# A change to a kernel

A Trainium2 kernel in raw Bass. Each change is traced through the code before it is run; then its result is given, and at the end why.

## The reference

~~~python
import numpy as np
import jax
import jax.numpy as jnp
def _softmax(x, axis=-1):
    return jax.nn.softmax(x, axis=axis)
def _gelu(x):
    return jax.nn.gelu(x, approximate=True)
def _silu(x):
    return jax.nn.silu(x)
def _sigmoid(x):
    return jax.nn.sigmoid(x)
def _layernorm(x, axis=-1, eps=1e-05):
    m = jnp.mean(x, axis=axis, keepdims=True)
    v = jnp.var(x, axis=axis, keepdims=True)
    return (x - m) / jnp.sqrt(v + eps)
def _scatter_add(tgt, idx, src, axis=0):
    return tgt.at[idx].add(src)
def _segment_sum(src, seg, n):
    return jax.ops.segment_sum(src, seg, n)
kernel_name = 'mk_seq_postln_d1_jaxref_r8_e421c1'
def setup_inputs(seed: int=0):
    np.random.seed(seed)
    _w = jnp.asarray
    def _L0_attn_setup():
        import jax, jax.numpy as jnp
        import numpy as np
        NEG_INF = -1e+30
        def rotary_pos_emb(x):
            B, T, H, D = x.shape
            exponents = (jnp.arange(0, D, 2)[:D // 2] // D).astype(jnp.float32)
            freqs = 1.0 / jnp.power(jnp.float32(1000.0), exponents)
            theta = jnp.arange(T, dtype=jnp.float32)[:, None] * freqs[None, :]
            cos = jnp.cos(theta)[None, :, None, :]
            sin = jnp.sin(theta)[None, :, None, :]
            xr = x.astype(jnp.float32).reshape(B, T, H, D // 2, 2)
            x0, x1 = (xr[..., 0], xr[..., 1])
            out = jnp.stack([x0 * cos - x1 * sin, x0 * sin + x1 * cos], axis=-1)
            return out.reshape(B, T, H, D).astype(x.dtype)
        def attention_fwd(x, wq, wk, wv, wo, n_heads=32):
            B, T, C = x.shape
            hd = C // n_heads
            xq = (x @ wq.T).reshape(B, T, n_heads, hd)
            xk = (x @ wk.T).reshape(B, T, n_heads, hd)
            xv = (x @ wv.T).reshape(B, T, n_heads, hd)
            xq = rotary_pos_emb(xq)
            xk = rotary_pos_emb(xk)
            scale = hd ** (-0.5)
            scores = jnp.einsum('bqhd,bkhd->bhqk', xq, xk) * scale
            causal = jnp.tril(jnp.ones((T, T), dtype=bool))
            scores = jnp.where(causal[None, None], scores, NEG_INF)
            probs = jax.nn.softmax(scores.astype(jnp.float32), axis=-1).astype(xq.dtype)
            out = jnp.einsum('bhqk,bkhd->bqhd', probs, xv).reshape(B, T, C)
            return out @ wo.T
        key = jax.random.key(seed)
        ks = jax.random.split(key, 5)
        B, T, C = (2, 256, 512)
        s = 0.02
        return {'x': jax.random.normal(ks[0], (B, T, C), jnp.float32), 'wq': jax.random.normal(ks[1], (C, C), jnp.float32) * s, 'wk': jax.random.normal(ks[2], (C, C), jnp.float32) * s, 'wv': jax.random.normal(ks[3], (C, C), jnp.float32) * s, 'wo': jax.random.normal(ks[4], (C, C), jnp.float32) * s}
    _L0_attn_in = _L0_attn_setup()
    def _L0_ffn_setup():
        import jax, jax.numpy as jnp
        import numpy as np
        HIDDEN = 512
        INTER = 1376
        def _ternary_quantize(w):
            scale = jnp.mean(jnp.abs(w))
            return jnp.clip(jnp.round(w / scale), -1.0, 1.0) * scale
        key = jax.random.key(seed)
        kx, kg, ku, kd = jax.random.split(key, 4)
        x = jax.random.normal(kx, (2, 256, HIDDEN), dtype=jnp.float32)
        w_gate = _ternary_quantize(jax.random.normal(kg, (INTER, HIDDEN), dtype=jnp.float32) * 0.02)
        w_up = _ternary_quantize(jax.random.normal(ku, (INTER, HIDDEN), dtype=jnp.float32) * 0.02)
        w_down = _ternary_quantize(jax.random.normal(kd, (HIDDEN, INTER), dtype=jnp.float32) * 0.02)
        return {'x': x, 'w_gate': w_gate, 'w_up': w_up, 'w_down': w_down}
    _L0_ffn_in = _L0_ffn_setup()
    _d = {'L0_attn_x': _L0_attn_in['x'], 'L0_attn_wq': _L0_attn_in['wq'], 'L0_attn_wk': _L0_attn_in['wk'], 'L0_attn_wv': _L0_attn_in['wv'], 'L0_attn_wo': _L0_attn_in['wo'], 'L0_ffn_w_gate': _L0_ffn_in['w_gate'], 'L0_ffn_w_up': _L0_ffn_in['w_up'], 'L0_ffn_w_down': _L0_ffn_in['w_down']}
    _x0 = _d['L0_attn_x']
    _d['L0_attn_x'] = jax.random.normal(jax.random.fold_in(jax.random.key(seed), 1), (4, 256, 512), dtype=_x0.dtype)
    del _x0
    return _d
def reference(L0_attn_x, L0_attn_wq, L0_attn_wk, L0_attn_wv, L0_attn_wo, L0_ffn_w_gate, L0_ffn_w_up, L0_ffn_w_down):
    def _L0_attn_ref(x, wq, wk, wv, wo):
        import jax, jax.numpy as jnp
        import numpy as np
        NEG_INF = -1e+30
        def rotary_pos_emb(x):
            B, T, H, D = x.shape
            exponents = (jnp.arange(0, D, 2)[:D // 2] // D).astype(jnp.float32)
            freqs = 1.0 / jnp.power(jnp.float32(1000.0), exponents)
            theta = jnp.arange(T, dtype=jnp.float32)[:, None] * freqs[None, :]
            cos = jnp.cos(theta)[None, :, None, :]
            sin = jnp.sin(theta)[None, :, None, :]
            xr = x.astype(jnp.float32).reshape(B, T, H, D // 2, 2)
            x0, x1 = (xr[..., 0], xr[..., 1])
            out = jnp.stack([x0 * cos - x1 * sin, x0 * sin + x1 * cos], axis=-1)
            return out.reshape(B, T, H, D).astype(x.dtype)
        def attention_fwd(x, wq, wk, wv, wo, n_heads=32):
            B, T, C = x.shape
            hd = C // n_heads
            xq = (x @ wq.T).reshape(B, T, n_heads, hd)
            xk = (x @ wk.T).reshape(B, T, n_heads, hd)
            xv = (x @ wv.T).reshape(B, T, n_heads, hd)
            xq = rotary_pos_emb(xq)
            xk = rotary_pos_emb(xk)
            scale = hd ** (-0.5)
            scores = jnp.einsum('bqhd,bkhd->bhqk', xq, xk) * scale
            causal = jnp.tril(jnp.ones((T, T), dtype=bool))
            scores = jnp.where(causal[None, None], scores, NEG_INF)
            probs = jax.nn.softmax(scores.astype(jnp.float32), axis=-1).astype(xq.dtype)
            out = jnp.einsum('bhqk,bkhd->bqhd', probs, xv).reshape(B, T, C)
            return out @ wo.T
        return attention_fwd(x, wq, wk, wv, wo)
    def _L0_ffn_ref(x, w_gate, w_up, w_down):
        import jax, jax.numpy as jnp
        import numpy as np
        HIDDEN = 512
        INTER = 1376
        def _ternary_quantize(w):
            scale = jnp.mean(jnp.abs(w))
            return jnp.clip(jnp.round(w / scale), -1.0, 1.0) * scale
        xf = x.astype(jnp.float32) / 128.0
        gate = jnp.einsum('bsh,ih->bsi', xf, w_gate)
        up = jnp.einsum('bsh,ih->bsi', xf, w_up)
        inter = jax.nn.silu(gate) * up
        inter_q = jnp.trunc(jnp.clip(inter * 128.0, -128.0, 127.0)).astype(jnp.int8)
        down = jnp.einsum('bsi,hi->bsh', inter_q.astype(jnp.float32), w_down)
        out = jnp.trunc(jnp.clip(down * 128.0, -128.0, 127.0)).astype(jnp.int8)
        return out
    x = L0_attn_x
    x = _layernorm(x + _L0_attn_ref(x, L0_attn_wq, L0_attn_wk, L0_attn_wv, L0_attn_wo), axis=-1)
    x = _layernorm(x + _L0_ffn_ref(x, L0_ffn_w_gate, L0_ffn_w_up, L0_ffn_w_down), axis=-1)
    return x
_drawn_inputs = setup_inputs
def setup_inputs(seed=0):
    import zlib
    import numpy as np
    out = dict(_drawn_inputs(seed))
    spreads = {}
    factors = {'L0_attn_wq': 8.0, 'L0_attn_wk': 7.902}
    for name, (base, spread) in spreads.items():
        noise = np.random.default_rng([zlib.crc32(name.encode()), seed]).standard_normal(out[name].shape)
        drawn = base * np.exp(spread * noise) if base else spread * noise
        out[name] = jnp.asarray(drawn.astype(out[name].dtype))
    for name, factor in factors.items():
        out[name] = (out[name] * factor).astype(out[name].dtype)
    return out
~~~

## The kernel

This version passes the check below. Parts that the changes do not touch are left out, as marked.

~~~python
import concourse.bass as bass
from concourse import mybir
from contextlib import ExitStack
F32 = mybir.dt.float32
F32R = mybir.dt.float32r
BF16 = mybir.dt.bfloat16
ALU = mybir.AluOpType
ACT = mybir.ActivationFunctionType
P = 128
B, T, C, H, D = 4, 256, 512, 32, 16
INTER = 1376
NI = -(-INTER // P)
NT = T // P
NTT = B * NT
NC = C // P
SW = 3 * P
BIG = 1.0e30
HUGE = 3.0e38
SLOT = 8 * D
SROWS = 6 * D
QPAIR = 2
OCT = 8
PAIRS = H // QPAIR
OCTS = H // OCT
NP = B * PAIRS
NO = B * OCTS
NQ = NP // 2
MCOLS = 72
MROWS = SROWS + 2 * OCT
Q_AT = (slice(0, 3), slice(3, 6, 2), slice(4, 5))
K_AT = (slice(2, 5), slice(1, 6, 4), slice(0, 1))
PIECE1, PIECE2 = 2, 5
QUARTER = 0.25
TO_HALVES = 2.0 ** 23 - 512
TO_WHOLES = 1024 - QUARTER
FROM_WHOLES = -(2.0 ** 23 + 512)
EPS = 1e-5
HALF = 512
NHALF = B * T // HALF
K_ID = 0
K_MASK = K_ID + P
K_ROT = K_MASK + 2 * P
K_HALF = K_ROT + 4 * NT
NK = K_HALF + 1
LAG_ST, LAG_PV, LAG_M = 7, 10, 5
STEPS = NP + LAG_PV - 1
R_PTS = 10
DENSE = [("proj", m, 0, (0, 1, 4, 5, 0, 1)[m], -1, 0) for m in range(6)] + [("proj", t, 1, 6 + t, -1, 0) for t in range(NT)]
for b in range(B):
    g = b * PAIRS
    if b:
        DENSE += [("outp", 1, b - 2, 1, g - 1, 2)] if b > 1 else []
    if b == 0:
        DENSE += [("proj", m, 1, m % 2, at, n) for m, at, n in ((2, 1, 3), (3, 4, 3), (4, 7, 4), (5, 11, 4))]
# ... lines 55 to 66 left out
PIECE_STEPS = (2, 3, 6, 10)
HALF1_STEPS = ({0: [0, 1], 1: [2, 3]}, {1: [0], 2: [1], 3: [2], 4: [3]})
SECOND_Q = (2, 3)
GU_STEPS = (3 * PAIRS - 1, 3 * PAIRS + 1, 3 * PAIRS + 8, 3 * PAIRS + 12)
EARLY = 2
DOWN = [(t, 0, C) for t in range(NTT - 1)] + [(NTT - 1, 0, C // 2), (NTT - 1, C // 2, C)]
def chunks(item):
    return NC if item[0] in ("proj", "outp", "gate", "up") else 1
def ended(g):
    return [i for i in DENSE if i[5] and i[4] + i[5] - 1 == g]
def split_at(g):
    return [b * OCTS + c for b in range(B) for c in range(OCTS) if (b + 1) * PAIRS + PIECE_STEPS[c] == g]
UNITS = [(0, c, 1) for c in range(NC)] + [(w, c, 2) for w in (1, 2, 3) for c in range(0, NC, 2)]
def layer(nc, xT, x, wqkvo, wgu, wd, consts, out):
    ctx = ExitStack()
    with ctx:
        def sb(name, shape, dt, where=ctx):
            return where.enter_context(nc.sbuf_tensor(name, shape, dt))
        K = sb("K", [P, NK], F32)
        ident = K[:, K_ID:K_ID + P]
        Y03 = sb("Y03", [P, 4 * C], F32)
        XH, XR, XL = [None] * 2, [None] * 2, [None] * 2
# ... lines 89 to 96 left out
        def weights(w):
            return ((WQH[:, 0, :, :], WQL[:, 0, :, :]), (WQH[:, 1, :, :], WQL[:, 1, :, :]), (WVH, WVL), (WOH, WOL))[w]
        def y_tile(t):
            return (Y03, Y47)[t // 4][:, (t % 4) * C:(t % 4 + 1) * C]
        ph1 = ctx.enter_context(ExitStack())
        WQH = sb("WQH", [P, 2, NC, C], F32R, ph1)
        WQL = sb("WQL", [P, 2, NC, C], F32R, ph1)
        WVH = sb("WVH", [P, NC, C], F32R, ph1)
        WVL = sb("WVL", [P, NC, C], F32R, ph1)
# ... lines 106 to 110 left out
        RQ = sb("RQ", [P, 4, C], F32, ph1)
        QS = sb("QS", [P, 2, NT, H // 2 * P], BF16, ph1)
        QT = [sb(f"QT{o}", [P, 2, OCT, T], BF16, ph1) for o in range(OCTS)]
        with ExitStack() as ph0:
            w_raw = sb("w_raw", [P, 4, NC, C], F32, ph0)
        PTS = sb("PTS", [P, R_PTS, SW], F32, ph1)
        ON = sb("ON", [P, NC, T], F32, ph1)
        OH = sb("OH", [P, NC, T], F32R, ph1)
        OL = sb("OL", [P, NC, T], F32R, ph1)
        OTT = sb("OTT", [P, 2, T], F32, ph1)
        OPK = sb("OPK", [P, T], F32, ph1)
        SM = sb("SM", [P, 3, SW], BF16, ph1)
        MT = sb("MT", [P, 2, T], BF16, ph1)
        V = sb("V", [P, 2, NT, H, 2 * D], F32, ph1)
        WOH = sb("WOH", [P, NC, C], F32R, ph1)
        WOL = sb("WOL", [P, NC, C], F32R, ph1)
        RES = sb("RES", [P, NT, C], F32, ph1)
        MP = sb("MP", [P, 2, NT, MCOLS], BF16, ph1)
        nb = sb("nb", [P, 2, NT, OCT], F32, ph1)
        identb = sb("identb", [P, NT, P], BF16, ph1)
        maskb = sb("maskb", [P, NT, P], BF16, ph1)
        rden = sb("rden", [P, 2, T // 32], F32, ph1)
        mv = sb("mv", [P, NT, 8], F32, ph1)
        st = sb("st", [P, NT, 6], F32, ph1)
        ph1.close()
        with ExitStack() as ph3:
            d_a = sb("d_a", [P, 2, C], F32, ph3)
            d_s = sb("d_s", [P, 2, C], F32, ph3)
            d_n = sb("d_n", [P, 2, 2, C], F32, ph3)
            z = sb("z", [P, 2, C], F32, ph3)
            o = sb("o", [P, 2, C], F32, ph3)
        NS = 4
        GH = sb("GH", [P, NS, 2 * NC * P], F32R)
        GL = sb("GL", [P, NS, 2 * NC * P], F32R)
        YH = [sb("YH0", [P, NC, HALF], F32R)]
        YL = [sb("YL0", [P, NC, HALF], F32R)]
# ... lines 147 to 156 left out
        IQ = sb("IQ", [P, NI * B * T], F32R)
        DH = sb("DH", [P, NI, C], F32R)
        DL = sb("DL", [P, NI, C], F32R)
        bank = [ctx.enter_context(nc.psum_tensor(f"bank{i}", [P, 512], F32)) for i in range(4)]
        s_pair = ctx.enter_context(nc.psum_tensor("s_pair", [P, 2, 512], F32))
        st_pair = ctx.enter_context(nc.psum_tensor("st_pair", [P, 2, 512], F32))
        bank += [s_pair[:, 0, :], s_pair[:, 1, :], st_pair[:, 0, :], st_pair[:, 1, :]]
        bAV = bank[2]
        bS = (bank[4], bank[5], bank[3])
        bD, bG, bU = bank[2:4], bank[4:6], bank[6:8]
        bAhead = bank[3]
        def down_bank(j):
            return bank[2 + j % 3]
        names = """w_in0 w_in1 w_in2 w_in3 w_in4 w_in5 w_in6 w_in7 w_in8 w_in9 k_in x_in0 x_in1 x_in2 x_in3 xh0 xl0 xl1 xt_in0 xt_in1 xn_in gu_in0 gu_in1 wd_in0 wd_in1
                   ident mask pads v_init w_hi w_lo xh xl
                   proj vals t1 rope hi rest mid lo v_sb stk00 stk01 stk02 stk03 stk10 stk11 stk12 stk13 stk20 stk21 stk22 stk23 stk30 stk31 stk32 stk33 sc mx mp0 mp mt_t mt_c mq0 mq1 stt pr pv tt rd pk on oh ol yp
                   res ln_dve ln_var ln_rstd y_out yt yh yl
                   gu_hi gu_lo wd_hi wd_lo g_mm u_mm gu_out sil uv f_clip f_abs f_sgn f_whole iq
                   dn o_abs o_sgn o_half o_whole o_cut o_sum z_st z_mv z_var z_rstd z_out stored0 stored1""".split()
        S = {n: ctx.enter_context(nc.semaphore("s_" + n)) for n in names}
        block = ctx.enter_context(nc.Block())
        def wait(eng, name, value):
            if not (isinstance(value, int) and value <= 0):
                eng.wait_ge(S[name], value)
        def slots(n, m, half, at):
            a, t = divmod(m, NT)
            return QS[:, a, t, :].rearrange("p (h k d) -> p h k d", k=8, d=D)[:, :, at, :]
        def by_block(tile):
            return tile.rearrange("p a (k n) -> p a k n", n=2 * D)
        def normalise_packed(eng):
            r = rden[:, :, :].rearrange("p a (k o) -> p a k o", o=1).broadcast_to((P, 2, T // 32, D))
            return eng.tensor_tensor(OPK[:, :].rearrange("p (k a d) -> p a k d", a=2, d=D), by_block(OTT[:, :, :])[:, :, :, 0:D], r, ALU.mult)
        def max_slots(r):
            return MP[:, r, :, 0:2 * OCT].rearrange("p t (k h) -> p t k h", k=2)
        def rotated(m, half):
            heads = slice(half * (H // 2), (half + 1) * (H // 2))
            return RQ[:, m, :].rearrange("p (h o d) -> p h o d", o=1, d=D)[:, heads, :, :]
        @block.sync
        def _(sp):
            def load_xt(b):
                wait(sp, "proj", (b - 1) * 4)
                wait(sp, "vals", (b - 1) * NT)
                sp.dma_start(XR[b % 2][:, :, :], xT[b].rearrange("(c p) t -> p c t", p=P)).then_inc(S[f"xt_in{b % 2}"], 16)
            def load_xn(b):
                wait(sp, "y_out", b * NT)
                sp.dma_start(RES[:, :, :], x[b].rearrange("(t p) c -> p t c", p=P)).then_inc(S["xn_in"], 16)
            def stacks(k):
                b, o = divmod(k, OCTS)
                wait(sp, "stt", OCT * (k - OCTS) + OCT)
                for a in range(2):
                    for t in range(NT):
                        sp.wait_ge(S["lo"], b * 8 + (o // 2) * 4 + a * NT + t + 1)
                        sp.dma_start_transpose(QT[o][:, a, :, t * P:(t + 1) * P],
                                               QS[:, a, t, (o % 2) * OCT * P:(o % 2 + 1) * OCT * P]).then_inc(S[f"stk{o}{a * NT + t}"], 16)
            def load_gu(i, slot):
                sp.wait_ge(S["proj"], 4 * (B - 1))
                sp.wait_ge(S["vals"], NT * (B - 1))
                wait(sp, "gu_lo", i - 1)
                sp.dma_start(gu_raw[:, slot, :], wgu[bass.ds(i, 1)].rearrange("o p n -> p (o n)")).then_inc(S[f"gu_in{slot}"], 16)
            def load_wd(i, slot):
                wait(sp, "wd_lo", i - 1)
                sp.dma_start(wd_raw[:, slot, :], wd[bass.ds(i, 1)].rearrange("o p n -> p (o n)")).then_inc(S[f"wd_in{slot}"], 16)
# ... lines 219 to 265 left out
        def _(pool):
            nc.gpsimd.memset(T1[:, 0, :], 0.0).then_inc(S["v_init"], 1)
            for i in range(2):
                nc.gpsimd.memset(V[:, i, :, :, :], 0.0).then_inc(S["v_init"], 1)
                pool.wait_ge(S["v_init"], 2 * i + 2)
                nc.gpsimd.memset(V[:, i, :, :, D:D + 1], 1.0).then_inc(S["v_init"], 1)
            def split_gu(i, raw, slot):
                pool.wait_ge(S["gu_hi"], i + 1)
                nc.gpsimd.tensor_tensor(GL[:, slot, :], gu_raw[:, raw, :], GH[:, slot, :].bitcast(F32), ALU.subtract).then_inc(S["gu_lo"], 1)
            def split_wd(i, slot):
                pool.wait_ge(S["wd_hi"], i + 1)
                at = bass.ds(i, 1)
                nc.gpsimd.tensor_tensor(DL[:, at, :].rearrange("p o n -> p (o n)"), wd_raw[:, slot, :],
                                        DH[:, at, :].rearrange("p o n -> p (o n)").bitcast(F32), ALU.subtract).then_inc(S["wd_lo"], 1)
            def x_lo(n):
                pool.wait_ge(S["xh"], n)
                nc.gpsimd.tensor_tensor(XL[n % 2][:, :, :], XR[n % 2][:, :, :], XH[n % 2][:, :, :].bitcast(F32), ALU.subtract).then_inc(S["xl"], 1)
            def rest(n, half, m):
                pool.wait_ge(S["hi"], n * 8 + half * 4 + m + 1)
                nc.gpsimd.tensor_tensor(rotated(m, half), rotated(m, half), slots(n, m, half, slice(PIECE1, PIECE1 + 1)), ALU.subtract).then_inc(S["rest"], 1)
            def third_piece(n, half, m):
                pool.wait_ge(S["mid"], n * 8 + half * 4 + m + 1)
                at = (Q_AT, K_AT)[m // NT][2]
                nc.gpsimd.tensor_tensor(slots(n, m, half, at), rotated(m, half), slots(n, m, half, slice(PIECE2, PIECE2 + 1)), ALU.subtract).then_inc(S["lo"], 1)
            def rstd(n, t):
                pool.wait_ge(S["ln_var"], n * NT + t + 1)
                nc.gpsimd.tensor_tensor(mv[:, t, 3:4], mv[:, t, 2:3], K[:, K_HALF:K_HALF + 1], ALU.pow).then_inc(S["ln_rstd"], 1)
            def normalise(o):
                pool.wait_ge(S["rd"], o + 1)
                wait(pool, "on", o)
                normalise_packed(nc.gpsimd).then_inc(S["pk"], 1)
            def chan_lo(o):
                c = o % OCTS
                pool.wait_ge(S["oh"], o + 1)
                nc.gpsimd.tensor_tensor(OL[:, c, :], ON[:, c, :], OH[:, c, :].bitcast(F32), ALU.subtract).then_inc(S["ol"], 1)
            rest(0, 0, 0)
            rest(0, 0, 1)
            third_piece(0, 0, 0)
            third_piece(0, 0, 1)
            for m in (2, 3):
                rest(0, 0, m)
                third_piece(0, 0, m)
            for g in range(STEPS):
                b, s = divmod(g, PAIRS)
                if b < B:
                    for m in HALF1_STEPS[b > 0].get(s, []):
                        rest(b, 1, m)
                        if m:
                            third_piece(b, 1, m - 1)
                        if m == 3:
                            third_piece(b, 1, m)
                if b + 1 < B:
                    for m in {9: [0], 10: [1], 11: [2], 12: [3]}.get(s, []):
                        rest(b + 1, 0, m)
# ... lines 320 to 349 left out
            for t in range(NTT):
                pool.wait_ge(S["z_var"], t + 1)
                nc.gpsimd.tensor_tensor(mz[:, t % 2, 3:4], mz[:, t % 2, 2:3], K[:, K_HALF:K_HALF + 1], ALU.pow).then_inc(S["z_rstd"], 1)
        @block.scalar
        def _(act):
            def w_hi(u):
                w, c, n = UNITS[u]
                act.wait_ge(S[f"w_in{u}"], 16)
                nc.scalar.activation(weights(w)[0][:, c:c + n, :], w_raw[:, w, c:c + n, :], ACT.Copy).then_inc(S["w_hi"], 1)
            def x_hi_first(c):
                act.wait_ge(S[f"x_in{c}"], 16)
                nc.scalar.activation(XH[0][:, c, :], XR[0][:, c, :], ACT.Copy).then_inc(S["xh0"], 1)
            def x_hi(n):
                act.wait_ge(S[f"xt_in{n % 2}"], (n + 1) // 2 * 16)
                wait(act, "proj", (n - 1) * 4)
                wait(act, "vals", (n - 1) * NT)
                nc.scalar.activation(XH[n % 2][:, :, :], XR[n % 2][:, :, :], ACT.Copy).then_inc(S["xh"], 1)
            def sine(n, m, at):
                a, t = divmod(m, NT)
                act.wait_ge(S["proj"], n * 4 + m + 1)
                wait(act, "rope", n * 4 + m - 1)
                sin = K[:, K_ROT + 4 * t + 2 * a + 1:K_ROT + 4 * t + 2 * a + 2]
                nc.scalar.activation(T1[:, m % 2, :], bank[at][:, :], ACT.Copy, scale=sin).then_inc(S["t1"], 1)
            def values(n, t, at):
                act.wait_ge(S["vals"], n * NT + t + 1)
                wait(act, "pv", (n - 1) * (H // 4))
                act.wait_ge(S["v_init"], 5)
                nc.scalar.activation(V[:, n % 2, t, :, 0:D], bank[at][:, :].rearrange("p (h d) -> p h d", d=D), ACT.Copy).then_inc(S["v_sb"], 1)
            def first_piece(n, half, m):
                act.wait_ge(S["rope"], n * 4 + m + 1)
                for i in range(2):
                    wait(act, f"stk{i}{m}" if half else f"stk{2 + i}{m}", 16 * (n + half))
                at = (Q_AT, K_AT)[m // NT][0]
                nc.scalar.activation(slots(n, m, half, at), rotated(m, half).broadcast_to((P, H // 2, 3, D)), ACT.Copy).then_inc(S["hi"], 1)
            def second_piece(n, half, m):
                act.wait_ge(S["rest"], n * 8 + half * 4 + m + 1)
                at = (Q_AT, K_AT)[m // NT][1]
                nc.scalar.activation(slots(n, m, half, at), rotated(m, half).broadcast_to((P, H // 2, 2, D)), ACT.Copy).then_inc(S["mid"], 1)
            def max_out(g):
                act.wait_ge(S["mt_t"], g + 1)
                wait(act, f"mq{g % 2}", 16 * (g // 2))
                nc.scalar.activation(MT[0:2 * OCT, g % 2, :], bAV[0:2 * OCT, T:2 * T], ACT.Copy).then_inc(S["mt_c"], 1)
            def max_rows(g):
                act.wait_ge(S["mt_c"], g + 1)
                act.dma_start(QT[g % OCTS][SROWS:MROWS, 0, :, :],
                              MT[0:2 * OCT, g % 2, :].rearrange("p (o t) -> p o t", o=1).broadcast_to((2 * OCT, OCT, T))).then_inc(S[f"mq{g % 2}"], 16)
            def exps(p, half):
                wait(act, "pv", (2 * p - R_PTS) // 4 + 1)
                act.wait_ge(S["stt"], 2 * p + half + 1)
                nc.scalar.activation(PTS[:, (2 * p + half) % R_PTS, :], st_pair[:, half, 0:SW], ACT.Exp, scale=-1.0).then_inc(S["pr"], 1)
            def chan_hi(o):
                n, c = divmod(o, OCTS)
                act.wait_ge(S["on"], o + 1)
                wait(act, "yp", n * NT)
                nc.scalar.activation(OH[:, c, :], ON[:, c, :], ACT.Copy).then_inc(S["oh"], 1)
            def y_hi(t, at):
                half, r = divmod(t, NTT // NHALF)
                act.wait_ge(S["yt"], t + 1)
                act.wait_ge(S["vals"], NT * B)
                nc.scalar.activation(YH[half][:, :, r * P:(r + 1) * P], bank[at][:, :].rearrange("p (c t) -> p c t", c=NC), ACT.Copy).then_inc(S["yh"], 1)
            def evacuate(item):
                kind, n, b, at = item[:4]
# ... lines 412 to 417 left out
                elif kind == "gate":
                    act.wait_ge(S["g_mm"], n + 1)
                    act.wait_ge(S["lo"], 8 * B)
                    nc.scalar.activation(f_sil[:, n, :], bank[at][:, :], ACT.Copy).then_inc(S["gu_out"], 1)
                elif kind == "up":
                    act.wait_ge(S["u_mm"], n + 1)
                    for i in range(OCTS):
                        for m in range(2 * NT):
                            act.wait_ge(S[f"stk{i}{m}"], 16 * B)
                    nc.scalar.activation(f_v[:, n, :], bank[at][:, :], ACT.Copy).then_inc(S["gu_out"], 1)
            def split_gu(i, raw, slot, used):
                act.wait_ge(S[f"gu_in{raw}"], (i - raw) * 8 + 16)
                if isinstance(i, int) and i < NS:
                    act.wait_ge(S["proj"], 4 * B)
                wait(act, "u_mm", used)
                nc.scalar.activation(GH[:, slot, :], gu_raw[:, raw, :], ACT.Copy).then_inc(S["gu_hi"], 1)
            def split_wd(i, slot):
                act.wait_ge(S[f"wd_in{slot}"], (i - slot) * 8 + 16)
                nc.scalar.activation(DH[:, bass.ds(i, 1), :].rearrange("p o n -> p (o n)"), wd_raw[:, slot, :], ACT.Copy).then_inc(S["wd_hi"], 1)
            for c in range(NC):
                act.dma_start(w_raw[:, 0, c, :], wqkvo[0, c * P:(c + 1) * P]).then_inc(S[f"w_in{c}"], 16)
            for c in range(NC):
                x_hi_first(c)
                w_hi(c)
            w_hi(4)
            w_hi(5)
            act.wait_ge(S["k_in"], 16)
            for name, dst, at in (("ident", identb, K_ID), ("mask", maskb, K_MASK + P)):
                twice = K[:, at:at + P].rearrange("p (o k) -> p o k", o=1).broadcast_to((P, NT, P))
                nc.scalar.activation(dst[:, :, :], twice, ACT.Copy).then_inc(S[name], 1)
            sine(0, 0, DENSE[0][3])
            w_hi(6)
            first_piece(0, 0, 0)
            sine(0, 1, DENSE[1][3])
            w_hi(7)
            first_piece(0, 0, 1)
            sine(0, 2, DENSE[2][3])
            second_piece(0, 0, 0)
            second_piece(0, 0, 1)
# ... lines 457 to 515 left out
            def magnitude_and_sign(n):
                act.wait_ge(S["f_clip"], n + 1)
                nc.scalar.activation(f_a[:, :], f_c[:, :], ACT.Abs).then_inc(S["f_abs"], 1)
                nc.scalar.activation(f_s[:, :], f_c[:, :], ACT.Sign).then_inc(S["f_sgn"], 1)
# ... lines 520 to 561 left out
        def _(dve):
            def w_lo(u):
                w, c, n = UNITS[u]
                dve.wait_ge(S["w_hi"], u + 1)
                c = slice(c, c + n)
                hi, lo = (m[:, c, :] for m in weights(w))
                nc.vector.tensor_tensor(lo, w_raw[:, w, c, :], hi.bitcast(F32), ALU.subtract).then_inc(S["w_lo"], 1)
# ... lines 569 to 580 left out
            def maximum(p):
                g, u = divmod(2 * p, OCT)
                if u == 0:
                    wait(dve, "mp", g - 1)
                for half in range(2):
                    dve.wait_ge(S["sc"], 2 * p + half + 1)
                    for t, cols in ((0, slice(0, P)), (1, slice(P, SW))):
                        above = K[:, K_MASK + P:K_MASK + 2 * P] if t == 0 else K[:, K_MASK:K_MASK + 2 * P]
                        last = nc.vector.tensor_tensor_reduce(out=SM[:, (2 * p + half) % 3, cols], in0=bS[(2 * p + half) % 3][:, cols], in1=above, scale=1.0, scalar=HUGE,
                                                              op0=ALU.add, op1=ALU.min, accum_out=nb[:, g % 2, t, u + half:u + half + 1])
                    last.then_inc(S["mx"], 1)
            def max_pieces(g):
                dve.wait_ge(S["mx"], OCT * g + OCT)
                dve.wait_ge(S["pads"], 3)
                wait(dve, "mt_t", g - 1)
                r, slot = g % 2, max_slots(g % 2)
                nc.vector.tensor_scalar(slot[:, :, 0, :], nb[:, r, :, :], -1.0, None, ALU.mult).then_inc(S["mp0"], 1)
                dve.wait_ge(S["mp0"], g + 1)
                nc.vector.scalar_tensor_tensor(out=slot[:, :, 1, :], in0=nb[:, r, :, :], scalar=-1.0, in1=slot[:, :, 0, :],
                                               op0=ALU.mult, op1=ALU.subtract).then_inc(S["mp"], 1)
            def quad_to_tokens(q):
                o, odd = divmod(q, 2)
                dve.wait_ge(S["pv"], q + 1)
                wait(dve, "pk", o)
                nc.vector.transpose(OTT[:, odd, :], bAV[:, 0:T]).then_inc(S["tt"], 1)
                if odd:
                    dve.wait_ge(S["tt"], q + 1)
                    nc.vector.reciprocal(rden[:, :, :], by_block(OTT[:, :, :])[:, :, :, D]).then_inc(S["rd"], 1)
            def normalise_last():
                dve.wait_ge(S["rd"], NO)
                wait(dve, "on", NO - 1)
                normalise_packed(nc.vector).then_inc(S["pk"], 1)
            def octet_to_channels(o):
                dve.wait_ge(S["pk"], o + 1)
                wait(dve, "ol", o - OCTS + 1)
                nc.vector.transpose(ON[:, o % OCTS, :], OPK[:, :]).then_inc(S["on"], 1)
            def chan_lo_last():
                o, c = NO - 1, OCTS - 1
                dve.wait_ge(S["oh"], o + 1)
                dve.wait_ge(S["ol"], o)
                nc.vector.tensor_tensor(OL[:, c, :], ON[:, c, :], OH[:, c, :].bitcast(F32), ALU.subtract).then_inc(S["ol"], 1)
            def residual(n, t, at):
                dve.wait_ge(S["xn_in"], n * 16 + 16)
                dve.wait_ge(S["yp"], n * NT + t + 1)
                nc.vector.tensor_tensor(RES[:, t, :], bank[at][:, :], RES[:, t, :], ALU.add).then_inc(S["res"], 1)
                dve.wait_ge(S["res"], n * NT + t + 1)
                nc.vector.bn_stats(st[:, t, :], RES[:, t, :]).then_inc(S["ln_dve"], 1)
                dve.wait_ge(S["ln_dve"], n * 2 * NT + 2 * t + 1)
                nc.vector.bn_aggr(mv[:, t, 0:2], st[:, t, :]).then_inc(S["ln_dve"], 1)
                dve.wait_ge(S["ln_dve"], n * 2 * NT + 2 * t + 2)
                nc.vector.tensor_scalar(mv[:, t, 2:3], mv[:, t, 1:2], EPS, None, ALU.add).then_inc(S["ln_var"], 1)
            def layernorm(n, t):
                dve.wait_ge(S["ln_rstd"], n * NT + t + 1)
                nc.vector.tensor_scalar(y_tile(n * NT + t), RES[:, t, :], mv[:, t, 0:1], mv[:, t, 3:4],
                                        ALU.subtract, ALU.mult).then_inc(S["y_out"], 1)
            def y_lo(t, at):
                half, r = divmod(t, NTT // NHALF)
                dve.wait_ge(S["yh"], t + 1)
                nc.vector.tensor_tensor(YL[half][:, :, r * P:(r + 1) * P], bank[at][:, :].rearrange("p (c t) -> p c t", c=NC),
                                        YH[half][:, :, r * P:(r + 1) * P].bitcast(F32), ALU.subtract).then_inc(S["yl"], 1)
            def use(item):
                kind, n, b, at = item[:4]
                if kind == "proj" and n < 4:
                    rotate(b, n, at)
                elif kind == "outp":
                    residual(b, n, at)
                elif kind == "yt":
                    y_lo(n, at)
            strips = QS[:, :, :, :].rearrange("p a t (h k) -> p (a t) h k", k=P)
            nc.vector.memset(strips[:, :, :, SROWS:P], 0.0).then_inc(S["pads"], 1)
            dve.wait_ge(S["pads"], 1)
            own = QS[:, 1, :, :].rearrange("p t (o h k) -> p t o h k", h=OCT, k=P)
            for h in range(OCT):
                last = nc.vector.memset(own[:, :, :, h, SROWS + h:SROWS + h + OCT + 1:OCT], 1.0)
            last.then_inc(S["pads"], 1)
            nc.vector.memset(MP[:, :, :, :], 0.0).then_inc(S["pads"], 1)
            for c in range(NC):
                dve.wait_ge(S["xh0"], c + 1)
                nc.vector.tensor_tensor(XL[0][:, c, :], XR[0][:, c, :], XH[0][:, c, :].bitcast(F32), ALU.subtract).then_inc(S["xl0"], 1)
                w_lo(c)
            w_lo(4)
            w_lo(5)
            dve.wait_ge(S["k_in"], 16)
            rotate(0, 0, DENSE[0][3])
# ... lines 665 to 668 left out
            rotate(0, 3, DENSE[3][3])
            dve.wait_ge(S["xh"], 1)
            nc.vector.tensor_tensor(XL[1][:, :, :], XR[1][:, :, :], XH[1][:, :, :].bitcast(F32), ALU.subtract).then_inc(S["xl1"], 1)
            w_lo(8)
            w_lo(9)
            dve.wait_ge(S["w_lo"], len(UNITS))
            for g in range(STEPS):
                b, s = divmod(g, PAIRS)
# ... lines 677 to 690 left out
            def silu_up(n, slot, v):
                early = isinstance(n, int) and n < EARLY
                dve.wait_ge(S["sil"], n + 1)
                dve.wait_ge(S["gu_out" if early else "u_mm"], 2 * n + 2 if early else n + 1)
                nc.vector.tensor_tensor(f_v[:, v, :], f_sil[:, slot, :], f_v[:, v, :] if early else bU[slot][:, :], ALU.mult).then_inc(S["uv"], 1)
            def whole(src, halves, wholes, sem, count):
                nc.vector.tensor_scalar(halves, src, -QUARTER, TO_HALVES, ALU.add, ALU.add).then_inc(S[sem], 1)
                dve.wait_ge(S[sem], count + 1)
                nc.vector.tensor_scalar(wholes, halves, TO_WHOLES, FROM_WHOLES, ALU.add, ALU.add).then_inc(S[sem], 1)
                dve.wait_ge(S[sem], count + 2)
            def truncate(n, at, v):
                dve.wait_ge(S["uv"], n + 1)
                nc.vector.tensor_scalar(f_c[:, :], f_v[:, v, :], -128.0, 127.0, ALU.max, ALU.min).then_inc(S["f_clip"], 1)
                dve.wait_ge(S["f_abs"], n + 1)
                whole(f_a[:, :], f_n[:, 0, :], f_n[:, 1, :], "f_whole", n * 2)
                dve.wait_ge(S["f_sgn"], n + 1)
                nc.vector.tensor_tensor(IQ[:, bass.ds(at, HALF)], f_n[:, 1, :], f_s[:, :], ALU.mult).then_inc(S["iq"], 1)
# ... lines 708 to 736 left out
            def second_layernorm(t, parts):
                r = t % 2
                dve.wait_ge(S["z_rstd"], t + 1)
                if t >= 2:
                    dve.wait_ge(S[f"stored{r}"], 16 * (t // 2))
                for first, end in parts:
                    nc.vector.tensor_scalar(o[:, r, first:end], z[:, r, first:end], mz[:, r, 0:1], mz[:, r, 3:4], ALU.subtract, ALU.mult).then_inc(S["z_out"], 1)
# ... lines 744 to 767 left out
        def _(pe):
            def product(dst, c, ah, al, bh, bl):
                nc.tensor.matmul(dst, ah, bh, start=(c == 0), stop=False)
                nc.tensor.matmul(dst, ah, bl, start=False, stop=False)
                return nc.tensor.matmul(dst, al, bh, start=False, stop=(c == NC - 1))
            def wait_read(item):
                name, n, b = item[:3]
                sem, count = {"proj": ("rope", 4 * b + n + 1) if n < 4 else ("v_sb", NT * b + n - 3), "outp": ("res", NT * b + n + 1),
                              "yt": ("yl", n + 1), "gate": ("gu_out", 2 * n + 1), "up": ("gu_out", 2 * n + 2)}[name]
                pe.wait_ge(S[sem], count)
            def bank_free(item):
                before = [i for i in DENSE[:DENSE.index(item)] if i[3] == item[3]]
                if before:
                    wait_read(before[-1])
            def weights_by_y(dst, slot, k, c, half):
                wh, wl = (m[:, slot, :].rearrange("p (k c n) -> p k c n", k=2, c=NC) for m in (GH, GL))
                return product(dst[:, :], c, wh[:, k, c, :], wl[:, k, c, :], YH[half][:, c, :], YL[half][:, c, :])
            def strips(dst, slot, k, which):
                for c in which:
                    last = weights_by_y(dst, slot, k, c, 0)
                return last
            def ahead(cols):
                wh, wl = (m[:, 0, :].rearrange("p (k c n) -> p k c n", k=2, c=NC) for m in (GH, GL))
                for c in range(NC):
                    last = product(bAhead[:, cols], c, wh[:, 0, c, :], wl[:, 0, c, :], YH[1][:, c, cols], YL[1][:, c, cols])
                return last
            def dense(item, c):
                what, n, m, at = item[:4]
                dst = bank[at]
                if c == 0:
                    bank_free(item)
                if what == "proj":
                    w, t = divmod(n, NT)
                    if m == 0:
                        pe.wait_ge(S["xl0"], c + 1)
                    elif c == 0 and m == 1:
                        pe.wait_ge(S["xl1"], 1)
                    elif c == 0:
                        pe.wait_ge(S["xl"], m - 1)
                    pe.wait_ge(S["w_lo"], c + 1 if w == 0 else NC + 2 * (w - 1) + c // 2 + 1)
                    tok = slice(t * P, (t + 1) * P)
                    last = product(dst[:, :], c, XH[m % 2][:, c, tok], XL[m % 2][:, c, tok], weights(w)[0][:, c, :], weights(w)[1][:, c, :])
                    done = "proj" if w < 2 else "vals"
                elif what == "outp":
                    if c == 0:
                        pe.wait_ge(S["w_lo"], NC + 6)
                    pe.wait_ge(S["ol"], m * OCTS + c + 1)
                    tok = slice(n * P, (n + 1) * P)
                    last = product(dst[:, :], c, OH[:, c, tok], OL[:, c, tok], WOH[:, c, :], WOL[:, c, :])
                    done = "yp"
                elif what in ("gate", "up"):
                    if c == 0:
                        pe.wait_ge(S["gu_lo"], n + 1)
                        pe.wait_ge(S["yl"], NTT // 2)
                    last = weights_by_y(dst, n, what == "up", c, 0)
                    done = "g_mm" if what == "gate" else "u_mm"
                else:
                    pe.wait_ge(S["y_out"], n + 1)
                    for i in range(NC):
                        last = nc.tensor.transpose(dst[:, i * P:(i + 1) * P], y_tile(n)[:, i * P:(i + 1) * P], ident)
                    done = "yt"
                if c == chunks(item) - 1:
                    last.then_inc(S[done], 1)
            def maxima(g):
                pe.wait_ge(S["mp"], g + 1)
                wait(pe, "tt", 2 * g - 2)
                for t in range(NT):
                    last = nc.tensor.matmul(bAV[0:MCOLS, T + t * P:T + (t + 1) * P], MP[:, g % 2, t, :], identb[:, 0, :], start=True, stop=True)
                last.then_inc(S["mt_t"], 1)
            def scores(p):
                b, j = divmod(p, PAIRS)
                o = j // 4
                if j % 4 == 0:
                    for m in range(2 * NT):
                        pe.wait_ge(S[f"stk{o}{m}"], 16 * (b + 1))
                for half in range(2):
                    wait(pe, "mx", 2 * p + half - 2)
                    q = QT[o][0:SROWS, 0, (2 * j + half) % OCT, :]
                    k = QT[o][0:SROWS, 1, (2 * j + half) % OCT, :]
                    to = bS[(2 * p + half) % 3]
                    nc.tensor.matmul(to[:, 0:P], q[:, 0:P], k[:, 0:P], start=True, stop=True)
                    nc.tensor.matmul(to[:, P:SW], q[:, P:T], k[:, 0:T], start=True, stop=True).then_inc(S["sc"], 1)
            def shifted(p):
                b, j = divmod(p, PAIRS)
                g = p // 4
                if p == 0:
                    pe.wait_ge(S["rope"], 4 + NT)
                if p % 4 == 0:
                    pe.wait_ge(S[f"mq{g % 2}"], 16 * (g // 2 + 1))
                for half in range(2):
                    wait(pe, "pr", 2 * p + half - 1)
                    q = QT[g % OCTS][0:MROWS, 0, (2 * j + half) % OCT, :]
                    k = QT[g % OCTS][0:MROWS, 1, (2 * j + half) % OCT, :]
                    to = st_pair[:, half, :]
                    nc.tensor.matmul(to[:, 0:T], maskb[:, 0, :], identb[:, :, :], start=True, stop=False)
                    nc.tensor.matmul(to[:, P:T], k[:, P:T], q[:, P:T], start=False, stop=False)
                    nc.tensor.matmul(to[:, 0:P], k[:, 0:P], q[:, 0:P], start=False, stop=True)
                    nc.tensor.matmul(to[:, T:SW], k[:, 0:P], q[:, P:T], start=True, stop=True).then_inc(S["stt"], 1)
            def pv(q):
                b, g = divmod(q, H // 4)
                wait(pe, "tt", q)
                wait(pe, "mt_c", min((2 * q + LAG_PV - LAG_M) // 4 + 1, NO))
                pe.wait_ge(S["pr"], 4 * q + 4)
                if g == 0:
                    pe.wait_ge(S["v_sb"], b * NT + NT)
                for key, to, blocks in ((0, slice(0, T), slice(0, 3, 2)), (1, slice(P, T), slice(1, 2))):
                    for r in range(4):
                        probs = PTS[:, (4 * q + r) % R_PTS, :].rearrange("p (k q) -> p k q", q=P)[:, blocks, :]
                        last = nc.tensor.matmul(bAV[32 * r:32 * r + 32, to], V[:, b % 2, key, 4 * g + r, :], probs,
                                                start=(key == 0), stop=(key == 1))
                last.then_inc(S["pv"], 1)
            def gate(n, i, slot, half, bank):
                pe.wait_ge(S["gu_lo"], i + 1)
                if not (isinstance(n, int) and n < 4):
                    pe.wait_ge(S["sil"], n - 1)
                for c in range(NC):
                    last = weights_by_y(bG[bank], slot, 0, c, half)
                last.then_inc(S["g_mm"], 1)
            def up(n, slot, half, bank):
                if not (isinstance(n, int) and n < 4):
                    pe.wait_ge(S["uv"], n - 1)
                for c in range(NC):
                    last = weights_by_y(bU[bank], slot, 1, c, half)
                last.then_inc(S["u_mm"], 1)
            pe.wait_ge(S["v_init"], 1)
            for n in (C, C // 2, C // 2, C // 4):
                nc.tensor.matmul(st_pair[:, 0, 0:n], T1[:, 0, 0:P], T1[:, 0, 0:n], start=True, stop=True)
            for w in range(2):
                for c in range(NC):
                    for item in DENSE[w * NT:(w + 1) * NT]:
                        dense(item, c)
            for item in DENSE[2 * NT:4 * NT]:
                for c in range(NC):
                    dense(item, c)
            pe.wait_ge(S["ident"], 1)
            pe.wait_ge(S["mask"], 1)
            for at in (2, 3):
                wait_read(DENSE[at])
            last_outp = DENSE[-4:-2]
            for g in range(STEPS):
                if g < NP:
                    scores(g)
                if LAG_M <= g <= NP + 1 and (g - LAG_M) % 4 == 0:
                    maxima((g - LAG_M) // 4)
                if LAG_ST <= g < NP + LAG_ST:
# ... lines 913 to 920 left out
                if g in (NP + 1, NP + 2):
                    pe.wait_ge(S["mx"], 2 * NP)
                    pe.wait_ge(S["gu_lo"], 3)
                    last = strips(bG[0], 2, 0, (0, 1) if g == NP + 1 else (2, 3))
                    if g == NP + 2:
                        last.then_inc(S["g_mm"], 1)
                if g == NP + 4:
                    pe.wait_ge(S["gu_lo"], 4)
# ... lines 929 to 932 left out
            for item in last_outp:
                dense(item, 2)
            strips(bG[1], 3, 0, (1, 2, 3)).then_inc(S["g_mm"], 1)
            for item in last_outp:
                dense(item, 3)
            pe.wait_ge(S["pr"], 2 * NP)
            strips(bU[0], 2, 1, range(NC)).then_inc(S["u_mm"], 1)
            strips(bU[1], 3, 1, (0, 1, 2))
            dense(DENSE[-2], 0)
            strips(bU[1], 3, 1, (3,)).then_inc(S["u_mm"], 1)
            dense(DENSE[-1], 0)
            pe.wait_ge(S["yl"], NTT - 2)
            ahead(slice(0, HALF // 2))
            pe.wait_ge(S["yl"], NTT)
            for n in range(NS, 2 * NS):
                if n == NS:
                    ahead(slice(HALF // 2, HALF)).then_inc(S["g_mm"], 1)
                else:
                    gate(n, n - NS, n - NS, 1, n % 2)
# ... lines 952 to 976 left out
def kernel(**inputs):
# ... lines 978 to 980 left out
    def pairs_apart(w):
        return w.reshape(H, D // 2, 2, C).transpose(0, 2, 1, 3).reshape(C, C)
    def padded(w):
        return np.concatenate([w, np.zeros((NI * P - INTER, C), w.dtype)])
# ... lines 985 to 1002 left out
    for name, v in (("xT", xs.transpose(0, 2, 1)), ("x", xs), ("wqkvo", wqkvo), ("wgu", gu), ("wd", wd), ("consts", k)):
        v = np.ascontiguousarray(v)
        arrays[name] = v
        args.append(nc.dram_tensor(name, v.shape, mybir.dt.from_np(v.dtype), kind="ExternalInput").ap())
    args.append(nc.dram_tensor("out", (B * T, C), F32, kind="ExternalOutput").ap())
# ... lines 1008 to 1011 left out
~~~

## The check

Each version is built for the chip and then run in the instruction-level simulator with its race detector on. The run must end, and the outputs must be finite and agree with the reference within bounds. A version can fail by a data race, a semaphore race, a deadlock, NaN or inf, wrong values, a read of memory that it has not written, or a refusal by the build. The simulator fills memory that was never written with NaN and refuses most reads of bytes that still belong to an earlier tile.

## Change 1, to the kernel above

~~~diff
--- before.py
+++ after.py
@@ -16,6 +16,7 @@
 SW = 3 * P
 BIG = 1.0e30
 HUGE = 3.0e38
+DEEP = 20.0
 SLOT = 8 * D
 SROWS = 6 * D
 QPAIR = 2
@@ -42,7 +43,7 @@
 K_ROT = K_MASK + 2 * P
 K_HALF = K_ROT + 4 * NT
 NK = K_HALF + 1
-LAG_ST, LAG_PV, LAG_M = 7, 10, 5
+LAG_ST, LAG_CUT, LAG_PV, LAG_M = 7, 8, 10, 5
 STEPS = NP + LAG_PV - 1
 R_PTS = 10
 DENSE = [("proj", m, 0, (0, 1, 4, 5, 0, 1)[m], -1, 0) for m in range(6)] + [("proj", t, 1, 6 + t, -1, 0) for t in range(NT)]
@@ -127,8 +128,7 @@
         RES = sb("RES", [P, NT, C], F32, ph1)
         MP = sb("MP", [P, 2, NT, MCOLS], BF16, ph1)
         nb = sb("nb", [P, 2, NT, OCT], F32, ph1)
-        identb = sb("identb", [P, NT, P], BF16, ph1)
-        maskb = sb("maskb", [P, NT, P], BF16, ph1)
+        identb = sb("identb", [P, P], BF16, ph1)
         rden = sb("rden", [P, 2, T // 32], F32, ph1)
         mv = sb("mv", [P, NT, 8], F32, ph1)
         st = sb("st", [P, NT, 6], F32, ph1)
@@ -168,8 +168,8 @@
         def down_bank(j):
             return bank[2 + j % 3]
         names = """w_in0 w_in1 w_in2 w_in3 w_in4 w_in5 w_in6 w_in7 w_in8 w_in9 k_in x_in0 x_in1 x_in2 x_in3 xh0 xl0 xl1 xt_in0 xt_in1 xn_in gu_in0 gu_in1 wd_in0 wd_in1
-                   ident mask pads v_init w_hi w_lo xh xl
-                   proj vals t1 rope hi rest mid lo v_sb stk00 stk01 stk02 stk03 stk10 stk11 stk12 stk13 stk20 stk21 stk22 stk23 stk30 stk31 stk32 stk33 sc mx mp0 mp mt_t mt_c mq0 mq1 stt pr pv tt rd pk on oh ol yp
+                   ident pads v_init w_hi w_lo xh xl
+                   proj vals t1 rope hi rest mid lo v_sb stk00 stk01 stk02 stk03 stk10 stk11 stk12 stk13 stk20 stk21 stk22 stk23 stk30 stk31 stk32 stk33 sc mx mp0 mp mt_t mt_c mq0 mq1 stt pr cut pv tt rd pk on oh ol yp
                    res ln_dve ln_var ln_rstd y_out yt yh yl
                    gu_hi gu_lo wd_hi wd_lo g_mm u_mm gu_out sil uv f_clip f_abs f_sgn f_whole iq
                    dn o_abs o_sgn o_half o_whole o_cut o_sum z_st z_mv z_var z_rstd z_out stored0 stored1""".split()
@@ -290,6 +290,10 @@
             def rstd(n, t):
                 pool.wait_ge(S["ln_var"], n * NT + t + 1)
                 nc.gpsimd.tensor_tensor(mv[:, t, 3:4], mv[:, t, 2:3], K[:, K_HALF:K_HALF + 1], ALU.pow).then_inc(S["ln_rstd"], 1)
+            def cut(h):
+                pool.wait_ge(S["pr"], h + 1)
+                own = PTS[:, h % R_PTS, :].rearrange("p (k q) -> p k q", q=P)[:, 0:3:2, :]
+                nc.gpsimd.affine_select(own, own, [[0, 2], [1, P]], ALU.is_ge, zero, base=0, channel_multiplier=-1).then_inc(S["cut"], 1)
             def normalise(o):
                 pool.wait_ge(S["rd"], o + 1)
                 wait(pool, "on", o)
@@ -298,6 +302,7 @@
                 c = o % OCTS
                 pool.wait_ge(S["oh"], o + 1)
                 nc.gpsimd.tensor_tensor(OL[:, c, :], ON[:, c, :], OH[:, c, :].bitcast(F32), ALU.subtract).then_inc(S["ol"], 1)
+            zero = nc.gpsimd.to_reg(0.0)
             rest(0, 0, 0)
             rest(0, 0, 1)
             third_piece(0, 0, 0)
@@ -307,6 +312,9 @@
                 third_piece(0, 0, m)
             for g in range(STEPS):
                 b, s = divmod(g, PAIRS)
+                if LAG_CUT <= g < NP + LAG_CUT:
+                    for half in range(2):
+                        cut(2 * (g - LAG_CUT) + half)
                 if b < B:
                     for m in HALF1_STEPS[b > 0].get(s, []):
                         rest(b, 1, m)
@@ -396,7 +404,7 @@
             def exps(p, half):
                 wait(act, "pv", (2 * p - R_PTS) // 4 + 1)
                 act.wait_ge(S["stt"], 2 * p + half + 1)
-                nc.scalar.activation(PTS[:, (2 * p + half) % R_PTS, :], st_pair[:, half, 0:SW], ACT.Exp, scale=-1.0).then_inc(S["pr"], 1)
+                nc.scalar.activation(PTS[:, (2 * p + half) % R_PTS, :], st_pair[:, half, 0:SW], ACT.Sigmoid, scale=-1.0).then_inc(S["pr"], 1)
             def chan_hi(o):
                 n, c = divmod(o, OCTS)
                 act.wait_ge(S["on"], o + 1)
@@ -442,9 +450,7 @@
             w_hi(4)
             w_hi(5)
             act.wait_ge(S["k_in"], 16)
-            for name, dst, at in (("ident", identb, K_ID), ("mask", maskb, K_MASK + P)):
-                twice = K[:, at:at + P].rearrange("p (o k) -> p o k", o=1).broadcast_to((P, NT, P))
-                nc.scalar.activation(dst[:, :, :], twice, ACT.Copy).then_inc(S[name], 1)
+            nc.scalar.activation(identb[:, :], ident, ACT.Copy).then_inc(S["ident"], 1)
             sine(0, 0, DENSE[0][3])
             w_hi(6)
             first_piece(0, 0, 0)
@@ -651,8 +657,9 @@
             dve.wait_ge(S["pads"], 1)
             own = QS[:, 1, :, :].rearrange("p t (o h k) -> p t o h k", h=OCT, k=P)
             for h in range(OCT):
-                last = nc.vector.memset(own[:, :, :, h, SROWS + h:SROWS + h + OCT + 1:OCT], 1.0)
-            last.then_inc(S["pads"], 1)
+                nc.vector.memset(own[:, :, :, h, SROWS + h:SROWS + h + OCT + 1:OCT], 1.0)
+            nc.vector.memset(strips[:, 0:NT, :, MROWS:MROWS + 1], DEEP)
+            nc.vector.memset(strips[:, NT:2 * NT, :, MROWS:MROWS + 1], 1.0).then_inc(S["pads"], 1)
             nc.vector.memset(MP[:, :, :, :], 0.0).then_inc(S["pads"], 1)
             for c in range(NC):
                 dve.wait_ge(S["xh0"], c + 1)
@@ -832,7 +839,7 @@
                 pe.wait_ge(S["mp"], g + 1)
                 wait(pe, "tt", 2 * g - 2)
                 for t in range(NT):
-                    last = nc.tensor.matmul(bAV[0:MCOLS, T + t * P:T + (t + 1) * P], MP[:, g % 2, t, :], identb[:, 0, :], start=True, stop=True)
+                    last = nc.tensor.matmul(bAV[0:MCOLS, T + t * P:T + (t + 1) * P], MP[:, g % 2, t, :], identb[:, :], start=True, stop=True)
                 last.then_inc(S["mt_t"], 1)
             def scores(p):
                 b, j = divmod(p, PAIRS)
@@ -856,23 +863,21 @@
                     pe.wait_ge(S[f"mq{g % 2}"], 16 * (g // 2 + 1))
                 for half in range(2):
                     wait(pe, "pr", 2 * p + half - 1)
-                    q = QT[g % OCTS][0:MROWS, 0, (2 * j + half) % OCT, :]
-                    k = QT[g % OCTS][0:MROWS, 1, (2 * j + half) % OCT, :]
+                    q = QT[g % OCTS][0:MROWS + 1, 0, (2 * j + half) % OCT, :]
+                    k = QT[g % OCTS][0:MROWS + 1, 1, (2 * j + half) % OCT, :]
                     to = st_pair[:, half, :]
-                    nc.tensor.matmul(to[:, 0:T], maskb[:, 0, :], identb[:, :, :], start=True, stop=False)
-                    nc.tensor.matmul(to[:, P:T], k[:, P:T], q[:, P:T], start=False, stop=False)
-                    nc.tensor.matmul(to[:, 0:P], k[:, 0:P], q[:, 0:P], start=False, stop=True)
-                    nc.tensor.matmul(to[:, T:SW], k[:, 0:P], q[:, P:T], start=True, stop=True).then_inc(S["stt"], 1)
+                    nc.tensor.matmul(to[:, 0:T], k[:, 0:P], q[:, 0:T], start=True, stop=True)
+                    nc.tensor.matmul(to[:, T:SW], k[:, P:T], q[:, P:T], start=True, stop=True).then_inc(S["stt"], 1)
             def pv(q):
                 b, g = divmod(q, H // 4)
                 wait(pe, "tt", q)
                 wait(pe, "mt_c", min((2 * q + LAG_PV - LAG_M) // 4 + 1, NO))
-                pe.wait_ge(S["pr"], 4 * q + 4)
+                pe.wait_ge(S["cut"], 4 * q + 4)
                 if g == 0:
                     pe.wait_ge(S["v_sb"], b * NT + NT)
-                for key, to, blocks in ((0, slice(0, T), slice(0, 3, 2)), (1, slice(P, T), slice(1, 2))):
+                for key, to, at in ((0, slice(0, T), slice(0, T)), (1, slice(P, T), slice(T, SW))):
                     for r in range(4):
-                        probs = PTS[:, (4 * q + r) % R_PTS, :].rearrange("p (k q) -> p k q", q=P)[:, blocks, :]
+                        probs = PTS[:, (4 * q + r) % R_PTS, at]
                         last = nc.tensor.matmul(bAV[32 * r:32 * r + 32, to], V[:, b % 2, key, 4 * g + r, :], probs,
                                                 start=(key == 0), stop=(key == 1))
                 last.then_inc(S["pv"], 1)
@@ -900,7 +905,6 @@
                 for c in range(NC):
                     dense(item, c)
             pe.wait_ge(S["ident"], 1)
-            pe.wait_ge(S["mask"], 1)
             for at in (2, 3):
                 wait_read(DENSE[at])
             last_outp = DENSE[-4:-2]
~~~

### Trace

1. Hunks in order.
- `DEEP = 20.0` and `LAG_CUT = 8` are added.
- `identb` shrinks to [P, P] and `maskb` goes. `rden`, `mv` and `st` move down 768 bytes.
- Semaphore `mask` goes and `cut` comes.
- Pool gains `cut(h)`, a register `zero`, and two cuts per step for g in 8..71.
- `exps` uses Sigmoid for Exp.
- ACT writes `identb` once, with no mask copy.
- DVE pads: row MROWS = 112 of each strip gets 20.0 (Q half) or 1.0 (K half). The `pads` increment moves to the last of these memsets.
- `maxima` reads `identb[:, :]`.
- `shifted` contracts 113 rows, in two matmuls instead of four.
- `pv` waits on `cut`, and its PTS column order changes.
- PE loses `wait_ge(S["mask"], 1)`.

2. Pad rows. `strips` is [P, 4, 16, 128]. Index 0:NT is a = 0, the Q side, and 2:4 is K. The zero memset over 96:128 is followed by `dve.wait_ge(S["pads"], 1)`. The `own` memsets fill 96+h and 104+h, at most 111, so row 112 overlaps none of them. The pieces fill slots 0..5, rows 0..95, so 112 survives every batch. `max_rows` writes `SROWS:MROWS`, partitions 96..111 of QT, and leaves 112. 20.0 and 1.0 are exact in BF16.

3. Does dropping the increment from the `own` memsets leave a transpose unordered? `pads` still counts 1, 2, 3, and `max_pieces` still waits for 3. The Trainium skill states that the Vector queue is strict FIFO, and the increment at 2 sits on a later DVE memset. SP reads QS after `lo`, which follows `mid`, `rest`, `hi` and `rope`; the printed rotate calls come after the memsets on DVE. The body of rotate is left out, but `first_piece` waits on `rope`. The transposes therefore follow the memsets.

4. `shifted` geometry. k[:, 0:P] against q[:, 0:T] gives key block 0 by queries 0..255 in columns 0:256. k[:, P:T] against q[:, P:T] gives key block 1 by query block 1 in 256:384. N is 256 and 128, inside one 2 KiB bank. Both matmuls have start=True and columns do not overlap. The second clears the bank's bits but not its data, and nothing accumulates afterwards. Contraction over partitions 0..112 reads initialised QT rows, since each transpose writes 128 strip columns. `stt` rises once per half on the second matmul, as `exps` expects. The reuse wait `pr >= 2p+half-1` remains, for example 1 for p=1, half=0, so the half-0 bank has been read.

5. Sign and value. `max_pieces` multiplies nb by -1, and nb is a minimum, so the bank holds minimum-shifted negative scores: d >= 0 up to rounding for allowed keys. Row 112 adds 20·1, so the activation evaluates sigmoid(-(d+20)). This equals e^-20·e^-d within about 2e-9 relative. The factor e^-20 multiplies numerator and the ones column of V alike and cancels in `rden`. The denominator is at least about 2e-9, a normal fp32 value. Future keys may have d far below zero; sigmoid is bounded by 1, so no inf replaces the mask. Hardware table accuracy at -20 is not given by the Trainium skill beyond a budget of 40 ULP. A sigmoid evaluated in a form that cancels near -20 would lose everything, so some uncertainty stays.

6. The cut. `own` takes blocks 0 and 2, the diagonal ones in the new layout. Pattern [[0,2],[1,P]] with multiplier -1 gives q - key, the same for both blocks; >= 0 keeps q >= key. Block 1 (key 0, query 1) is wholly causal and needs no cut. The operands are fp32 in SBUF, so Pool's lack of PSUM access is not touched. Each core works on its own partitions, in place. `zero` is assigned before the first call in the loop. `to_reg(0.0)` is an unprinted builder call, and nothing shown contradicts it.

7. `pv`. Key 0 uses PTS 0:256 into bAV columns 0:256; key 1 uses 256:384 into 128:256 with start=False. Key 0 set those bits in each 32-partition quadrant, so the sum is right. The four r values occupy four different quadrants.

8. Does replacing the `pr` wait lose the uncut middle block? `cut(h)` waits `pr >= h+1`, and the PE waits `cut >= 4q+4`. For q=0, that is h=0..3; for q=31, 128 with h up to 127. ACT's writes precede each cut and reach PE through it. Slot reuse: h=10 waits `pv >= 1`, and pv(0) itself followed cut 4, so slot 0 is free. For p=63 the wait is (116)//4+1 = 30, covering quad 29 with h=116 and 117, exactly the slots reused. No race here.

9. Can the new Pool wait close a cycle? At Pool step g, cut serves pair g-8, whose `shifted` is at PE step g-1. Scores at PE step 16b+8 need half-1 `lo` from Pool steps about 16b+1..16b+4, ahead of Pool step 16b+9. Scores at 16(b+1) need half 0, started by Pool steps 16b+9..12, ahead of 16b+17. STEPS is 73, and 2q+10 ends at 72 for q=31, which suggests that `pv(q)` runs there. It needs cuts from Pool step 2q+9. At q=2o+1 this is Pool step 4o+11, where cut comes first, so `normalise(o)` must not stand before that step. Its calls and the pv calls are left out. The last cut is at g=71, before step 72. The printed order shows no cycle.

10. Moved memory. `identb` goes from 512 to 256 bytes and `maskb`'s 512 vanish. Only the small `rden`, `mv`, `st` shift, near the top of ph1, by 768 bytes. Buffers that are written early in the second phase (GH, GL, YH0) start at the base of the released space. IQ, DH and DL lie higher. Their exact offsets include left-out lines, but `yl >= NTT` at the PE follows every `y_out`, hence the last use of `mv`. Nothing printed places a late write on a live small tile. Space falls.

11. Removed waits. `mask` guarded only `maskb`, whose reader is gone. `ident` is still waited by PE before maxima, and ACT waits `k_in` before it. DVE maxima still read the K mask after `k_in`. The semaphore count is unchanged.

12. Weighing. No fault follows from the printed code. The riskiest new access is Pool's in-place write of PTS between ACT's write and PE's read; `pe.wait_ge(S["cut"], 4 * q + 4)` with `pool.wait_ge(S["pr"], h + 1)` closes it. What remains is sigmoid at -20 and the left-out position of `normalise`. The forecast is a pass.

Verdict before the run: it passes the check (chance of passing: 82 in 100).

### Result

The version passed the check. It also gave the right result on a Trainium2 chip.

## Why change 1 passed

A near version produced NaN or inf:

~~~text
NonfiniteError: dt.float32@st_pair_set:[[1024, 128], [1, 384]]_acted has 54 nonfinite elements, 0.10986328125%
~~~

From that version to this one:

~~~diff
--- before.py
+++ after.py
@@ -17,4 +17,5 @@
 BIG = 1.0e30
 HUGE = 3.0e38
+DEEP = 20.0
 SLOT = 8 * D
 SROWS = 6 * D
@@ -404,5 +405,5 @@
                 wait(act, "pv", (2 * p - R_PTS) // 4 + 1)
                 act.wait_ge(S["stt"], 2 * p + half + 1)
-                nc.scalar.activation(PTS[:, (2 * p + half) % R_PTS, :], st_pair[:, half, 0:SW], ACT.Exp, scale=-1.0).then_inc(S["pr"], 1)
+                nc.scalar.activation(PTS[:, (2 * p + half) % R_PTS, :], st_pair[:, half, 0:SW], ACT.Sigmoid, scale=-1.0).then_inc(S["pr"], 1)
             def chan_hi(o):
                 n, c = divmod(o, OCTS)
@@ -657,6 +658,7 @@
             own = QS[:, 1, :, :].rearrange("p t (o h k) -> p t o h k", h=OCT, k=P)
             for h in range(OCT):
-                last = nc.vector.memset(own[:, :, :, h, SROWS + h:SROWS + h + OCT + 1:OCT], 1.0)
-            last.then_inc(S["pads"], 1)
+                nc.vector.memset(own[:, :, :, h, SROWS + h:SROWS + h + OCT + 1:OCT], 1.0)
+            nc.vector.memset(strips[:, 0:NT, :, MROWS:MROWS + 1], DEEP)
+            nc.vector.memset(strips[:, NT:2 * NT, :, MROWS:MROWS + 1], 1.0).then_inc(S["pads"], 1)
             nc.vector.memset(MP[:, :, :, :], 0.0).then_inc(S["pads"], 1)
             for c in range(NC):
@@ -862,6 +864,6 @@
                 for half in range(2):
                     wait(pe, "pr", 2 * p + half - 1)
-                    q = QT[g % OCTS][0:MROWS, 0, (2 * j + half) % OCT, :]
-                    k = QT[g % OCTS][0:MROWS, 1, (2 * j + half) % OCT, :]
+                    q = QT[g % OCTS][0:MROWS + 1, 0, (2 * j + half) % OCT, :]
+                    k = QT[g % OCTS][0:MROWS + 1, 1, (2 * j + half) % OCT, :]
                     to = st_pair[:, half, :]
                     nc.tensor.matmul(to[:, 0:T], k[:, 0:P], q[:, 0:T], start=True, stop=True)
~~~

The weak point is the unmasked future half of the diagonal blocks. The old kernel added `maskb` through the PE before the activation; that matmul is gone, and the `cut` runs only after it. DVE's minimum in `maximum` still includes the mask, so a shifted value d >= 0, up to rounding, is assured only for allowed keys. A future key may have d far below zero, where Exp with `scale=-1.0` exceeds fp32 range (above about 88.7).

The near version did exactly that. Its message names the `_acted` result of `st_pair` with 54 nonfinite elements; 54 of 128 × 384 = 49152 is the printed 0.10986%. The message gives no positions, but allowed keys have d >= 0 and an Exp of about 1 at most, so by elimination these are future keys of the diagonal blocks. The check stops at the activation's output, before `affine_select` could replace them.

Here `ACT.Sigmoid` is at most 1 for any argument. Row 112, `DEEP` on the Q side and 1.0 on the K side, is read through `0:MROWS + 1` and adds 20, so allowed keys give e^-20·e^-d to about 2e-9 relative. The factor cancels because the ones column of V carries it into `rden`. The deciding rule, finite activation outputs, comes from the message; the bound is arithmetic on the code. Sigmoid without `DEEP` was not run; it would bend allowed weights near d = 0.

The trace in hindsight. The forecast was right. Step 5 decided it: bounded sigmoid in place of the mask, and the e^-20 factor cancelling in `rden`. Steps 6 and 8 close the cut's pattern and its order between `pr` and `cut`. The recount holds: rows up to 111 for `own`, 30 for the `pv` wait at p = 63, last cut at g = 71, 768 bytes freed.

Steps 9 and 10 leaned on left-out lines for the `normalise` and `pv` calls and for the second-phase addresses, and step 6 on the unprinted `to_reg`. The pass settles the build, deadlock and race doubts in the simulator. The stated chip result settles sigmoid's usefulness near -20 for these inputs.

To carry over. When a mask is moved from before an exponential to after it, check the activation on the masked entries themselves, since the shift bounds only the allowed ones. If a bounded function replaces it, check that the offset makes it proportional to the exponential and that the factor reaches numerator and denominator alike.
